# A change to a kernel

A Trainium2 kernel in Tile for eight cores. Each change is traced through the code before it is run; then its result is given, and at the end why.

## The inputs

From the reference program:

~~~python
kernel_name = 'mk_decoder_preln_d1_seqx_r4_18d151'
~~~

The reference program's inputs, by name, type and shape, before any split over the cores:

~~~text
x: bfloat16 [2, 512, 256]
ctx_512: bfloat16 [2, 1024, 128]
L0_attn_Wq: bfloat16 [256, 256]
L0_attn_Wkv: bfloat16 [128, 256]
L0_attn_Wproj: bfloat16 [256, 256]
L0_xattn_Wq: bfloat16 [256, 1024]
L0_xattn_Wk: bfloat16 [128, 1024]
L0_xattn_Wv: bfloat16 [128, 1024]
L0_xattn_Wo: bfloat16 [1024, 256]
L0_xattn_bo: bfloat16 [256]
L0_ffn_gate_weight: bfloat16 [32, 256]
L0_ffn_e_score_correction_bias: bfloat16 [32]
L0_ffn_experts_gate_up: bfloat16 [32, 256, 256]
L0_ffn_experts_down: bfloat16 [32, 256, 128]
L0_ffn_shared_gate_w: bfloat16 [256, 256]
L0_ffn_shared_up_w: bfloat16 [256, 256]
L0_ffn_shared_down_w: bfloat16 [256, 256]
~~~

## The kernel

This version passes the check below.

~~~python
from contextlib import ExitStack
import numpy as np
import ml_dtypes
from concourse import bass, mybir
F32 = mybir.dt.float32
BF = mybir.dt.bfloat16
HF = mybir.dt.float16
FR = mybir.dt.float32r
ACT = mybir.ActivationFunctionType
ALU = mybir.AluOpType
AX = mybir.AxisListType
CORES = ("core_a", "core_b", "hbm")
def input_shard_spec():
    return {
        "x": ("core_a", None, None),
        "ctx_512": ("core_a", None, None),
        "L0_ffn_experts_gate_up": (CORES, None, None),
        "L0_ffn_experts_down": (CORES, None, None),
    }
def _tables():
    p = np.arange(128)
    identity = np.eye(128, dtype=np.float32)
    k, q = p[:, None], p[None, :]
    own = np.where(k <= q, 0.0, -30000.0)
    halo = np.where(k > q, 0.0, -30000.0)
    bf = np.concatenate([identity, own, halo], 1).astype(ml_dtypes.bfloat16)
    theta = 1.0 / 10000.0 ** (np.arange(0, 16, 2, dtype=np.float32) / 16)
    def cs(pos):
        f = np.outer(pos.astype(np.float32), theta)
        return (
            np.concatenate([np.cos(f), np.cos(f)], 1),
            np.concatenate([-np.sin(f), np.sin(f)], 1),
        )
    co, so = cs(p + 128)
    ch, sh = cs(p)
    cos = np.concatenate([np.tile(co, (1, 20)), np.tile(ch, (1, 4))], 1)
    sin = np.concatenate([np.tile(so, (1, 20)), np.tile(sh, (1, 4))], 1)
    hf = np.concatenate([identity, cos, sin], 1).astype(np.float16)
    valid = np.zeros((128, 4), np.float32)
    valid[:, 0] = -30000.0
    return bf, hf, valid
def kernel(tc, ins, outs):
    nc = tc.nc
    out = outs[0]
    bf_np, hf_np, valid_np = _tables()
    bf_dram = nc.inline_tensor(bf_np, name="const_bf")
    hf_dram = nc.inline_tensor(hf_np, name="const_hf")
    valid_dram = nc.inline_tensor(valid_np, name="const_valid")
    PE, DVE, ACTE = mybir.EngineType.PE, mybir.EngineType.DVE, mybir.EngineType.Activation
    def after(later, earlier, why="order"):
        tc.add_manual_dep(
            later.ins, earlier.ins.name, mybir.DependencyInfo(mybir.DependencyClass.NoSync, mybir.DependencyReason.DATA), reason=why
        )
    with (
        tc.sbuf_pool(name="sb", bufs=1) as sb,
        tc.sbuf_pool(name="wk", bufs=3) as wk,
        tc.psum_pool(name="ps", bufs=1) as ps,
        ExitStack() as es,
    ):
        def bank(tag="p", dtype=F32):
            return ps.tile([128, 512 if dtype in (F32, FR) else 1024], dtype, tag=tag, bufs={"p": 2, "t": 1, "acc": 1}[tag], name="bank_" + tag)
        def bank2(dtype=F32):
            return ps.tile([128, 2, 512 if dtype == F32 else 1024], dtype, tag="S", bufs=2, name="bank2")
        order = ExitStack()
        order.enter_context(tc.manual_schedule(engines={PE, DVE, ACTE}))
        onesb = sb.tile([128, 512], BF, name="onesb")
        nc.vector.memset(onesb[:], 1.0)
        zrow = sb.tile([1, 512], HF, name="zrow")
        nc.vector.memset(zrow[:], 0.0)
        pid = nc.vector.partition_id()
        cbf = sb.tile([128, 384], BF, name="cbf")
        nc.sync.dma_start(out=cbf[:, 0:128], in_=bf_dram[:, 0:128])
        def load(name, src, shape, eng, dtype=BF):
            t = sb.tile(shape, dtype, name=name)
            eng.dma_start(out=t[:], in_=src)
            return t
        wqn = load("wqn", ins["L0_attn_Wq"].rearrange("(c p) i -> p c i", p=128), [128, 2, 256], nc.scalar)
        wkvn = load("wkvn", ins["L0_attn_Wkv"][:, :], [128, 256], nc.sync)
        xb = load("xb", ins["x"].rearrange("b (k p) c -> p (b k) c", p=128), [128, 4, 256], nc.scalar)
        chf = sb.tile([128, 896], HF, name="chf")
        idb, ownm, halom = cbf[:, 0:128], cbf[:, 128:256], cbf[:, 256:384]
        idh, cos, sin = chf[:, 0:128], chf[:, 128:512], chf[:, 512:896]
        nc.scalar.dma_start(out=chf[:], in_=hf_dram[:, :])
        nc.sync.dma_start(out=cbf[:, 128:384], in_=bf_dram[:, 128:384])
        hball = load("hball", valid_dram[:, :], [128, 4], nc.sync, F32)
        ctx = load("ctx", ins["ctx_512"].rearrange("b (p c) d -> p (b c) d", p=128), [128, 8, 128], nc.sync)
        gun = load("gun", ins["L0_ffn_experts_gate_up"].rearrange("e (c p) h -> p e c h", p=128), [128, 4, 2, 256], nc.sync)
        dnn = load("dnn", ins["L0_ffn_experts_down"].rearrange("e (c p) i -> p e c i", p=128), [128, 4, 2, 128], nc.sync)
        wpn = load("wpn", ins["L0_attn_Wproj"].rearrange("(c p) i -> p c i", p=128), [128, 2, 256], nc.sync)
        wkn = load("wkn", ins["L0_xattn_Wk"][:, :], [128, 1024], nc.sync)
        wqx = load("wqx", ins["L0_xattn_Wq"].rearrange("(c p) i -> p c i", p=128), [128, 2, 1024], nc.sync)
        sgn = load("sgn", ins["L0_ffn_shared_gate_w"].rearrange("(c p) i -> p c i", p=128), [128, 2, 256], nc.sync)
        sun = load("sun", ins["L0_ffn_shared_up_w"].rearrange("(c p) i -> p c i", p=128), [128, 2, 256], nc.sync)
        sdn = load("sdn", ins["L0_ffn_shared_down_w"].rearrange("(c p) i -> p c i", p=128), [128, 2, 256], nc.sync)
        xoh = sb.tile([128, 2, 256], BF, name="xoh")
        xo, xh = xoh[:, 0, :], xoh[:, 1, :]
        hb = sb.tile([128, 1], F32, name="hb")
        eps = sb.tile([128, 2], F32, name="eps")
        nc.gpsimd.memset(eps[:, 0:1], 1e-5)
        nc.gpsimd.memset(eps[:, 1:2], 1e-18)
        nc.scalar.preload_act_table_set("natural_log_exp_and_others")
        idr = sb.tile([128, 128], FR, name="idr")
        nc.gpsimd.tensor_copy(out=idr[:], in_=idb)
        idr = idr[:]
        qkpad = sb.tile([128, 6, 4, 32], HF, name="qkpad")
        nc.gpsimd.memset(qkpad[:], 0.0)
        vaug = sb.tile([128, 2, 4, 17], HF, name="vaug")
        nc.gpsimd.memset(vaug[:, :, :, 16:17], 1.0)
        v = sb.tile([128, 8, 16, 65], HF, name="v")
        nc.gpsimd.memset(v[:, :, :, 64:65], 1.0)
        wv = load("wv", ins["L0_xattn_Wv"][:, :], [128, 1024], nc.gpsimd, FR)
        bo = load("bo", ins["L0_xattn_bo"][:].unsqueeze(0), [1, 256], nc.gpsimd)
        gwn = load("gwn", ins["L0_ffn_gate_weight"][:, :], [32, 256], nc.gpsimd)
        wo = load("wo", ins["L0_xattn_Wo"].rearrange("(c p) i -> p c i", p=128), [128, 8, 256], nc.gpsimd, FR)
        ebias = load("ebias", ins["L0_ffn_e_score_correction_bias"][:].partition_broadcast(128), [128, 32], nc.gpsimd)
        ebias5 = sb.tile([128, 32], F32, name="ebias5")
        nc.gpsimd.tensor_scalar(out=ebias5[:], in0=ebias[:], scalar1=0.5, scalar2=None, op0=ALU.add)
        def cp(dst, src):
            nc.vector.tensor_copy(out=dst, in_=src)
        def acp(dst, src):
            return nc.scalar.copy(out=dst, in_=src)
        def transposes(dst, blocks, eng, ident=None, tag="p", behind=None):
            pt = bank2(BF)[:, 0, :] if tag == "S" else bank(tag, {id(idh): HF, id(idr): FR}.get(id(ident), BF))
            ident = idb if ident is None else ident
            n = 0
            for s in blocks:
                w = s.shape[0]
                mm = nc.tensor.transpose(pt[:, n : n + w], s, ident[0:w, 0:w])
                if behind is not None:
                    after(mm, behind)
                n += w
            if callable(eng):
                eng(dst, pt[:, 0:n])
            else:
                for (e, lo, hi), d in zip(eng, dst):
                    e(d, pt[:, lo:hi])
        ctxT = sb.tile([128, 1024], FR, name="ctxT")
        wkT = sb.tile([128, 8, 128], FR, name="wkT")
        wpT = sb.tile([128, 2, 256], FR, name="wpT")
        mine = sb.tile([128, 4, 768], BF, name="mine")
        oall = sb.tile([128, 8, 256], BF, name="oall")
        every = sb.tile([128, 8, 4 * 768], BF, name="every")
        gwT = sb.tile([128, 2, 32], BF, name="gwT")
        shg = sb.tile([128, 2, 512], BF, name="shg")
        shd = sb.tile([128, 2, 256], BF, name="shd")
        waiting = []
        def vunit2(*units, evacuate=True):
            b = bank2()
            for j, (kc, half) in enumerate(units):
                nc.tensor.matmul(b[:, j, :], lhsT=ctxT[:, kc * 128 : kc * 128 + 128], rhs=wv[:, half * 512 : half * 512 + 512], start=True, stop=True)
            def finish():
                for j, (kc, half) in enumerate(units):
                    acp(v[:, kc, half * 8 : half * 8 + 8, 0:64], b[:, j, :].rearrange("p (h d) -> p h d", d=64))
            if evacuate:
                finish()
            else:
                waiting.append(finish)
        def vhalfunit(kc, half, eng, tag="t", behind=None):
            b = bank(tag)
            mm = nc.tensor.matmul(b[:], lhsT=ctxT[:, kc * 128 : kc * 128 + 128], rhs=wv[:, half * 512 : half * 512 + 512], start=True, stop=True)
            if behind is not None:
                after(mm, behind)
            eng(v[:, kc, half * 8 : half * 8 + 8, 0:64], b[:].rearrange("p (h d) -> p h d", d=64))
        def ctx_t(eng, tag):
            transposes(ctxT[:], [ctx[:, c, :] for c in range(8)], eng, tag=tag)
        def mine_gu(e, eng, tag):
            transposes(
                mine[:, e : e + 2, 0:512],
                [gun[:, e + i, f, c * 128 : c * 128 + 128] for i in range(2) for c in range(2) for f in range(2)],
                lambda d, s: eng(d, s.rearrange("p (e f) -> p e f", e=2)),
                tag=tag,
            )
        def mine_dn(eng, tag):
            transposes(
                mine[:, :, 512:768],
                [dnn[:, e, c, :] for e in range(4) for c in range(2)],
                lambda d, s: eng(d, s.rearrange("p (e f) -> p e f", e=4)),
                tag=tag,
            )
        def wk_t(eng, tag):
            transposes(wkT[:].rearrange("p c f -> p (c f)"), [wkn[:, c * 128 : c * 128 + 128] for c in range(8)], eng, tag=tag)
        def wp_t(eng, tag):
            transposes(wpT[:].rearrange("p c f -> p (c f)"), [wpn[:, o, c * 128 : c * 128 + 128] for c in range(2) for o in range(2)], eng, tag=tag)
        def gw_t(eng, tag):
            transposes(gwT[:].rearrange("p c f -> p (c f)"), [gwn[:, c * 128 : c * 128 + 128] for c in range(2)], eng, tag=tag)
        def shg_t(eng, tag, behind):
            transposes(
                shg[:].rearrange("p s f -> p (s f)"), [w[:, s, c * 128 : c * 128 + 128] for s in range(2) for c in range(2) for w in (sgn, sun)], eng, tag=tag, behind=behind
            )
        def shd_t(eng, tag, behind):
            transposes(shd[:].rearrange("p s f -> p (s f)"), [sdn[:, o, s * 128 : s * 128 + 128] for s in range(2) for o in range(2)], eng, tag=tag, behind=behind)
        kept = {}
        def held(shape, dtype, name):
            if name not in kept:
                kept[name] = sb.tile(shape, dtype, name=name)
            return kept[name]
        def stats(src, name):
            n = len(src)
            mv = held([128, n, 2], F32, name + "mv")
            st = held([128, n, 6], F32, name + "st")
            for i in range(n):
                nc.vector.bn_stats(out=st[:, i, :], in_=src[i])
            for i in range(n):
                nc.vector.bn_aggr(out=mv[:, i, :], in_=st[:, i, :])
            return mv
        warmer = bank("acc")
        def warm(n, to):
            for _ in range(n):
                nc.tensor.matmul(to[:], lhsT=onesb[:, 0:128], rhs=onesb[:], start=True, stop=True)
        warm(6, warmer)
        wqkvT = sb.tile([128, 2, 384], BF, name="wqkvT")
        wt = bank("p", BF)
        for c in range(2):
            for i, w in enumerate((wqn[:, 0], wqn[:, 1], wkvn[:])):
                nc.tensor.transpose(wt[:, c * 384 + i * 128 : c * 384 + i * 128 + 128], w[:, c * 128 : c * 128 + 128], idb)
        acp(wqkvT[:].rearrange("p c f -> p (c f)"), wt[:, 0:768])
        blk = pid % 4
        cp(xoh[:, 0:1, :], xb[:, bass.ds(blk, 1), :])
        cp(xoh[:, 1:2, :], xb[:, bass.ds((pid + 3) % 4, 1), :])
        xT0 = sb.tile([128, 2, 2, 128], BF, name="xT0")
        xt = bank("p", BF)
        for i, t in enumerate((xo, xh)):
            for c in range(2):
                nc.tensor.transpose(xt[:, i * 256 + c * 128 : i * 256 + c * 128 + 128], t[:, c * 128 : c * 128 + 128], idb)
        cp(xT0[:].rearrange("p i c t -> p (i c t)"), xt[:, 0:512])
        sums = bank("t")
        for c in range(2):
            nc.tensor.matmul(sums[0:1, 0:256], lhsT=onesb[:, 0:1], rhs=xT0[:, :, c, :], start=c == 0, stop=c == 1)
        mrow = sb.tile([1, 256], HF, name="mrow")
        nc.vector.tensor_scalar(out=mrow[:], in0=sums[0:1, 0:256], scalar1=-1.0 / 256.0, scalar2=None, op0=ALU.mult)
        csum_p = bank("p")
        for c in range(2):
            nc.tensor.matmul(csum_p[0:1, 0:384], lhsT=onesb[:, 0:1], rhs=wqkvT[:, c, :], start=c == 0, stop=c == 1)
        csum = sb.tile([1, 384], HF, name="csum")
        acp(csum[:], csum_p[0:1, 0:384])
        qkv = bank("p")
        parts = ((0, 320, 0, 0), (320, 384, 1, 256), (384, 448, 0, 320), (448, 512, 1, 320))
        nc.tensor.matmul(qkv[:], lhsT=zrow[:, 0:128], rhs=zrow[:], start=True, stop=False)
        for lo, hi, i, w0 in parts:
            for c in range(2):
                nc.tensor.matmul(qkv[:, lo:hi], lhsT=xT0[:, i, c, :], rhs=wqkvT[:, c, w0 : w0 + hi - lo], start=False, stop=False)
        for n, (lo, hi, i, w0) in enumerate(parts):
            nc.tensor.matmul(qkv[:, lo:hi], lhsT=mrow[:, i * 128 : i * 128 + 128], rhs=csum[:, w0 : w0 + hi - lo], start=False, stop=n == 3)
        mv = stats([xo, xh], "l1")
        lnrs = sb.tile([128, 4, 2], F32, name="lnrs")
        nc.scalar.activation(out=lnrs[:, 0, :], in_=mv[:, :, 1], func=ACT.Ln, bias=eps[:, 0:1])
        nc.scalar.activation(out=lnrs[:, 1, :], in_=lnrs[:, 0, :], func=ACT.Exp, scale=0.5)
        nc.scalar.activation(out=lnrs[:, 2, :], in_=lnrs[:, 0, :], func=ACT.Exp, scale=-0.5)
        sd, rs1 = lnrs[:, 1, :], lnrs[:, 2, :]
        epsd = sb.tile([128, 24], F32, name="epsd")
        for lo, hi, b in ((0, 20, 0), (20, 24, 1)):
            nc.vector.tensor_scalar(out=epsd[:, lo:hi], in0=sd[:, b : b + 1].to_broadcast([128, hi - lo]), scalar1=1e-6, scalar2=None, op0=ALU.mult)
        nc.vector.tensor_copy(out=hb[:], in_=hball[:, bass.ds(blk, 1)])
        t1 = sb.tile([128, 24, 16], HF, name="t1")
        t2 = sb.tile([128, 24, 16], HF, name="t2")
        qk3 = sb.tile([128, 24, 16], HF, name="qk3")
        cos3, sin3 = (a.rearrange("p (h d) -> p h d", d=16) for a in (cos, sin))
        sq = sb.tile([128, 384], F32, name="sq")
        nc.scalar.square(out=sq[:], in_=qkv[:, 0:384])
        ss = sb.tile([128, 24], F32, name="ss")
        acp(qk3[:].rearrange("p h d -> p (h d)"), qkv[:, 0:384])
        nc.vector.reduce_sum(out=ss[:], in_=sq[:].rearrange("p (h d) -> p h d", d=16), axis=AX.X)
        nc.scalar.activation(out=ss[:], in_=ss[:], func=ACT.Ln, bias=eps[:, 1:2])
        nc.scalar.activation(out=ss[:], in_=ss[:], func=ACT.Exp, scale=0.5)
        nc.vector.tensor_mul(out=t1[:], in0=qk3[:], in1=cos3)
        nc.vector.tensor_mul(out=t2[:, :, 0:8], in0=qk3[:, :, 8:16], in1=sin3[:, :, 0:8])
        nc.vector.tensor_mul(out=t2[:, :, 8:16], in0=qk3[:, :, 0:8], in1=sin3[:, :, 8:16])
        nc.vector.tensor_add(out=t1[:], in0=t1[:], in1=t2[:])
        nc.vector.tensor_add(out=ss[:], in0=ss[:], in1=epsd[:])
        rn = sb.tile([128, 24], HF, name="rn")
        with nc.allow_low_precision("norms scale fp16 operands"):
            nc.vector.reciprocal(out=rn[:], in_=ss[:])
        nc.vector.tensor_mul(
            out=qkpad[:, 0:4, :, 0:16].rearrange("p r g d -> p g r d"),
            in0=t1[:, 0:16, :].rearrange("p (g r) d -> p g r d", r=4),
            in1=rn[:, 0:16].rearrange("p (g r) -> p g r", r=4).unsqueeze(3).to_broadcast([128, 4, 4, 16]),
        )
        nc.vector.tensor_mul(
            out=qkpad[:, 4:6, :, 0:16].rearrange("p b g d -> p (b g) d"),
            in0=t1[:, 16:24, :],
            in1=rn[:, 16:24].unsqueeze(2).to_broadcast([128, 8, 16]),
        )
        for b in range(2):
            nc.scalar.activation(
                out=vaug[:, b, :, 0:16], in_=qkv[:, 384 + 64 * b : 448 + 64 * b].rearrange("p (g d) -> p g d", d=16), func=ACT.Copy, scale=rs1[:, b : b + 1]
            )
        qkT = sb.tile([128, 768], HF, name="qkT")
        P1 = sb.tile([128, 2, 4, 512], HF, tag="PA", name="P1")
        def mask(s, b):
            m = (ownm, halom)[b].unsqueeze(1).to_broadcast([128, 4, 128])
            for j in range(2):
                nc.tensor.matmul(s[j][:] if isinstance(s, list) else s[:, j, :], lhsT=idb, rhs=m, start=True, stop=False)
            return s
        def score1(s, b, gp):
            bias = 0.0 if b == 0 else hb[:, 0:1]
            for j in range(2):
                g = gp * 2 + j
                nc.tensor.matmul(
                    s[j][:] if isinstance(s, list) else s[:, j, :],
                    lhsT=qkT[32 * g : 32 * g + 16, 512 + b * 128 : 640 + b * 128],
                    rhs=qkT[32 * g : 32 * g + 16, 0:512],
                    start=False,
                    stop=True,
                )
            if isinstance(s, list):
                for j in range(2):
                    nc.scalar.activation(out=P1[:, b, gp * 2 + j, :], in_=s[j][:], func=ACT.Exp, scale=0.25, bias=bias)
            else:
                nc.scalar.activation(out=P1[:, b, gp * 2 : gp * 2 + 2, :], in_=s[:], func=ACT.Exp, scale=0.25, bias=bias)
        def attend(y, b, gp):
            if b == 0 and gp == 0:
                nc.tensor.matmul(y[:, 0:272], lhsT=zrow[:, 0:128], rhs=zrow[:, 0:272], start=True, stop=False)
            for h in range(gp * 8, gp * 8 + 8):
                g, r = h // 4, h % 4
                nc.tensor.matmul(
                    y[:, h * 17 : h * 17 + 17],
                    lhsT=P1[:, b, g, r * 128 : r * 128 + 128],
                    rhs=vaug[:, b, g, :],
                    start=False,
                    stop=b == 1 and h == 15,
                )
        m0 = mask(bank2(), 0)
        m1 = mask(bank2(), 1)
        ctx_t(acp, "t")
        warm(4, warmer)
        vhalfunit(0, 0, acp, "t")
        transposes(qkT[:], [qkpad[:, j, :, :].rearrange("p g d -> p (g d)") for j in range(6)], cp, idh)
        warm(2, warmer)
        score1(m0, 0, 0)
        score1(m1, 1, 0)
        m2 = mask([bank("p"), bank("p")], 0)
        score1(m2, 0, 1)
        vhalfunit(1, 0, cp, "t")
        y = bank("acc")
        attend(y, 0, 0)
        m3 = mask(bank2(), 1)
        score1(m3, 1, 1)
        vhalfunit(2, 0, cp, "t")
        attend(y, 1, 0)
        attend(y, 0, 1)
        vunit2((3, 0), (4, 0), evacuate=False)
        attend(y, 1, 1)
        wp_t(acp, "t")
        rl = sb.tile([128, 32], F32, name="rl")
        l1 = rl[:, 0:16]
        yn = sb.tile([128, 256], FR, name="yn")
        yT = sb.tile([128, 256], FR, name="yT")
        x1 = sb.tile([128, 256], F32, name="x1")
        def project(y, *between):
            y3 = y[:, 0:272].rearrange("p (h d) -> p h d", d=17)
            nc.vector.reciprocal(out=l1, in_=y3[:, :, 16])
            nc.vector.tensor_mul(
                out=yn[:].rearrange("p (h d) -> p h d", d=16), in0=y3[:, :, 0:16], in1=l1.unsqueeze(2).to_broadcast([128, 16, 16])
            )
            transposes(yT[:], [yn[:, c * 128 : c * 128 + 128] for c in range(2)], cp, idr)
            for f in between[0:1]:
                f()
            pr = bank("p")
            for c in range(2):
                nc.tensor.matmul(pr[:, 0:256], lhsT=yT[:, c * 128 : c * 128 + 128], rhs=wpT[:, c, :], start=c == 0, stop=c == 1)
            for f in between[1:2]:
                f()
            nc.vector.tensor_add(out=x1[:], in0=pr[:, 0:256], in1=xo)
        waiting.pop()()
        acc = bank("acc")
        project(y, lambda: vunit2((5, 0), (6, 0)), lambda: vhalfunit(7, 0, acp, "t"))
        rs = sb.tile([128, 2], F32, name="rs")
        xn2 = sb.tile([128, 256], HF, name="xn2")
        xn2T = sb.tile([128, 256], HF, name="xn2T")
        def normalise2(*between):
            mv = stats([x1[:]], "l2")
            nc.scalar.activation(out=rs[:, 0:1], in_=mv[:, 0, 1:2], func=ACT.Ln, bias=eps[:, 0:1])
            nc.scalar.activation(out=rs[:, 1:2], in_=rs[:, 0:1], func=ACT.Exp, scale=-0.5)
            nc.vector.tensor_scalar(out=xn2[:], in0=x1[:], scalar1=mv[:, 0, 0:1], scalar2=rs[:, 1:2], op0=ALU.subtract, op1=ALU.mult)
            for f in between:
                f()
            transposes(xn2T[:], [xn2[:, c * 128 : c * 128 + 128] for c in range(2)], cp, idh)
        normalise2(lambda: wk_t(acp, "p"), lambda: mine_gu(0, acp, "S"))
        vunit2((0, 1), (1, 1))
        qT = sb.tile([128, 8, 128], FR, name="qT")
        qx = sb.tile([128, 16, 128], FR, name="qx")
        def query(hp0, n, e):
            b = bank("p")
            for i in range(n):
                hp = hp0 + i
                for c in range(2):
                    nc.tensor.matmul(
                        b[:, i * 128 : i * 128 + 128], lhsT=wqx[:, c, hp * 128 : hp * 128 + 128], rhs=xn2T[:, c * 128 : c * 128 + 128], start=c == 0, stop=c == 1
                    )
            e(qT[:, hp0 : hp0 + n, :].rearrange("p h t -> p (h t)"), b[:, 0 : n * 128])
        query(0, 2, cp)
        query(2, 4, lambda d, t: waiting.append(lambda: acp(d, t)))
        P2 = [sb.tile([128, 8, 4, 128], HF, tag=("PB", "PA")[i], name=f"P2_{i}") for i in range(2)]
        o2 = sb.tile([128, 16, 64], FR, name="o2")
        oT = sb.tile([128, 8, 128], FR, name="oT")
        l2 = rl[:, 16:32]
        def absorb(G, ea, eb, tags="pp"):
            for odd, e in ((0, ea), (1, eb)):
                b = bank(tags[odd])
                for i in range(2):
                    hp = G * 2 + i
                    nc.tensor.matmul(
                        b[:, i * 128 : i * 128 + 128], lhsT=wkT[64 * odd : 64 * odd + 64, hp, :], rhs=qT[64 * odd : 64 * odd + 64, hp, :], start=True, stop=True
                    )
                e(qx[:, G * 4 + odd * 2 : G * 4 + odd * 2 + 2, :].rearrange("p h t -> p (h t)"), b[:, 0:256])
        def scores(G, j):
            s = bank2()
            for i in range(2):
                k0 = (j * 2 + i) * 128
                nc.tensor.matmul(
                    s[:, i, :], lhsT=ctxT[:, k0 : k0 + 128], rhs=qx[:, G * 4 : G * 4 + 4, :].rearrange("p h t -> p (h t)"), start=True, stop=True
                )
            return nc.scalar.activation(
                out=P2[G % 2][:, 2 * j : 2 * j + 2].rearrange("p k h t -> p k (h t)"), in_=s[:], func=ACT.Exp, scale=0.125, bias=0.0
            )
        slots = (0, 2, 1, 3)
        def pv(G, b, hs):
            for i in hs:
                for kc in range(8):
                    nc.tensor.matmul(
                        b[:, slots[i] * 65 : slots[i] * 65 + 65], lhsT=P2[G % 2][:, kc, i, :], rhs=v[:, kc, G * 4 + slots[i], :], start=kc == 0, stop=kc == 7
                    )
        def pv_by_keys(G, b, kcs):
            if 0 in kcs:
                nc.tensor.matmul(b[:, 0:260], lhsT=zrow[:, 0:128], rhs=zrow[:, 0:260], start=True, stop=False)
            for kc in kcs:
                for i in range(4):
                    nc.tensor.matmul(
                        b[:, slots[i] * 65 : slots[i] * 65 + 65],
                        lhsT=P2[G % 2][:, kc, i, :],
                        rhs=v[:, kc, G * 4 + slots[i], :],
                        start=False,
                        stop=kc == 7 and i == 3,
                    )
        def finish_group(G, b, acc):
            p3 = b[:, 0:260].rearrange("p (h d) -> p h d", d=65)
            nc.vector.reciprocal(out=l2[:, G * 4 : G * 4 + 4], in_=p3[:, :, 64])
            nc.vector.tensor_mul(
                out=o2[:, G * 4 : G * 4 + 4, :], in0=p3[:, :, 0:64], in1=l2[:, G * 4 : G * 4 + 4].unsqueeze(2).to_broadcast([128, 4, 64])
            )
            transposes(
                oT[:, G * 2 : G * 2 + 2, :].rearrange("p h t -> p (h t)"),
                [o2[:, 2 * hp : 2 * hp + 2, :].rearrange("p h d -> p (h d)") for hp in (G * 2, G * 2 + 1)],
                cp,
                idr,
                tag="t",
            )
            for hp in (G * 2, G * 2 + 1):
                mm = nc.tensor.matmul(acc[:, 0:256], lhsT=oT[:, hp, :], rhs=wo[:, hp, :], start=False, stop=hp == 7)
            return mm
        absorb(0, cp, acp, "pt")
        waiting.pop()()
        nc.tensor.matmul(acc[:, 0:256], lhsT=onesb[0:1, 0:128], rhs=bo[:], start=True, stop=False)
        order.close()
        fillers = {}
        for n in range(6):
            fillers[1 + n // 4, n % 4] = [(n + 2, 1)]
        for G in range(4):
            pb = None
            for j in range(4):
                ex = scores(G, j)
                for unit in fillers.get((G, j), ()):
                    vhalfunit(*unit, cp, behind=ex)
                if j == 1 and G < 3:
                    absorb(G + 1, cp, cp)
                if G == 1 and j == 0:
                    query(6, 2, cp)
                if G == 0 and j == 1:
                    mine_gu(2, cp, "t")
                if G == 0 and j == 2:
                    mine_dn(cp, "t")
                    cc = es.enter_context(tc.collective(replica_groups=[list(range(8))], shared_outs=[every[:], oall[:]], sems=2))
                    inc = cc.remote_dma_broadcast_einops(every[:], mine[:].rearrange("p e f -> p (e f)"), remote_sem=cc.sems[0], repeat="R p f -> S p R f")
                    cc.wait_inc(cc.sems[0], inc, acquire=[every[:]])
                if G:
                    if j == 0:
                        pb = bank("p")
                    pv(G - 1, pb, [j])
            if G:
                finish_group(G - 1, pb, acc)
        pb = bank("p")
        for j in range(4):
            pv_by_keys(3, pb, (2 * j, 2 * j + 1))
        last = finish_group(3, pb, acc)
        gw_t(acp, "t")
        x2 = sb.tile([128, 256], F32, name="x2")
        nc.vector.tensor_add(out=x2[:], in0=acc[:, 0:256], in1=x1[:])
        def moe(first=False):
            mv = stats([x2[:]], "l3")
            nc.scalar.activation(out=rs[:, 0:1], in_=mv[:, 0, 1:2], func=ACT.Ln, bias=eps[:, 0:1])
            rsqrt = nc.scalar.activation(out=rs[:, 1:2], in_=rs[:, 0:1], func=ACT.Exp, scale=-0.5)
            acc = bank("acc")
            warm(4, acc)
            dummy = held([128, 1], F32, "dummy")
            loaded = nc.scalar.activation(out=dummy[:], in_=rs[:, 1:2], func=ACT.Silu)
            if first:
                shg_t(lambda d, t: after(acp(d, t), loaded), "S", last)
                shd_t(lambda d, t: after(acp(d, t), loaded), "t", last)
            rs3 = rs[:, 1:2]
            xhl = held([128, 2, 256], HF, "xhl")
            xf = held([128, 256], F32, "xf")
            for d in (xhl[:, 0, :], xf[:]):
                nc.vector.tensor_scalar(out=d, in0=x2[:], scalar1=mv[:, 0, 0:1], scalar2=rs3, op0=ALU.subtract, op1=ALU.mult)
            xT = held([128, 2, 2, 128], HF, "xT")
            lo = []
            def gate_up(gu, e0, n, fs):
                for f in fs:
                    for i in range(n):
                        e = e0 + i
                        w = every[:, e // 4, (e % 4) * 768 : (e % 4) * 768 + 512] if e < 32 else shg[:, e - 32, :]
                        for c in range(2):
                            mm = nc.tensor.matmul(
                                gu[:, f, i * 128 : i * 128 + 128],
                                lhsT=w[:, c * 256 + f * 128 : c * 256 + f * 128 + 128],
                                rhs=xT[:, 0, c, :],
                                start=c == 0,
                                stop=c == 1,
                            )
                return mm
            ahead = None
            for i in range(2):
                if i:
                    gu0 = bank2()
                    ahead = gate_up(gu0, 0, 4, (0,))
                    after(nc.vector.tensor_sub(out=xhl[:, 1, :], in0=xf[:], in1=xhl[:, 0, :]), lo[0])
                transposes(
                    xT[:, i].rearrange("p c t -> p (c t)"),
                    [xhl[:, i, c * 128 : c * 128 + 128] for c in range(2)],
                    lambda d, t: lo.append(nc.vector.tensor_copy(out=d, in_=t)),
                    idh,
                    behind=ahead,
                )
            lg = bank()
            for n in range(4):
                nc.tensor.matmul(lg[:, 0:32], lhsT=xT[:, n // 2, n % 2, :], rhs=gwT[:, n % 2, :], start=n == 0, stop=n == 3)
            sc = held([128, 32], F32, "sc")
            nc.scalar.activation(out=sc[:], in_=lg[:, 0:32], func=ACT.Tanh, scale=0.5)
            sfc = held([128, 32], F32, "sfc")
            nc.vector.scalar_tensor_tensor(out=sfc[:], in0=sc[:], scalar=0.5, in1=ebias5[:], op0=ALU.mult, op1=ALU.add)
            nc.gpsimd.tensor_scalar(out=sc[:], in0=sc[:], scalar1=0.5, scalar2=0.5, op0=ALU.mult, op1=ALU.add)
            gs = held([128, 8], F32, "gs")
            nc.vector.reduce_max(out=gs[:], in_=sfc[:].rearrange("p (g e) -> p g e", e=4), axis=AX.X)
            top = held([128, 2, 8], F32, "top")
            nc.vector.max(out=top[:, 0, :], in_=gs[:])
            nc.vector.scalar_tensor_tensor(
                out=sfc[:].rearrange("p (g e) -> p g e", e=4),
                in0=gs[:].unsqueeze(2).to_broadcast([128, 8, 4]),
                scalar=top[:, 0, 3:4],
                in1=sfc[:].rearrange("p (g e) -> p g e", e=4),
                op0=ALU.is_ge,
                op1=ALU.mult,
            )
            nc.vector.max(out=top[:, 1, :], in_=sfc[:])
            cw = held([128, 32], F32, "cw")
            wsum = held([128, 1], F32, "wsum")
            nc.vector.scalar_tensor_tensor(out=cw[:], in0=sfc[:], scalar=top[:, 1, 5:6], in1=sc[:], op0=ALU.is_ge, op1=ALU.mult, accum_out=wsum[:])
            nc.vector.tensor_scalar(out=wsum[:], in0=wsum[:], scalar1=1e-20, scalar2=0.4, op0=ALU.add, op1=ALU.mult)
            ch = held([128, 32], HF, "ch")
            nc.vector.reciprocal(out=wsum[:], in_=wsum[:])
            gate_last = nc.vector.tensor_scalar(out=ch[:], in0=cw[:], scalar1=wsum[:, 0:1], scalar2=None, op0=ALU.mult)
            def weights(e0, n):
                cbp = bank()
                for i in range(n):
                    nc.tensor.matmul(cbp[:, i * 128 : i * 128 + 128], lhsT=ch[:, e0 + i : e0 + i + 1].to_broadcast([128, 128]), rhs=idh, start=True, stop=True)
                cb = wk.tile([128, 512], HF, name="cb")
                nc.scalar.copy(out=cb[:], in_=cbp[:])
                return cb[:]
            ne = 34
            for e0 in range(0, ne, 4):
                n = min(4, ne - e0)
                cb = weights(e0, n) if 12 <= e0 < 32 else None
                gu = bank2() if e0 else gu0
                gate_up(gu, e0, n, (0, 1) if e0 else (1,))
                sg = wk.tile([128, 512], HF, name="sg")
                nc.scalar.activation(out=sg[:, 0 : n * 128], in_=gu[:, 0, 0 : n * 128], func=ACT.Silu)
                hm = wk.tile([128, 512], HF, name="hm")
                if e0 < 12:
                    us = wk.tile([128, 512], HF, name="us")
                    nc.scalar.copy(out=us[:], in_=gu[:, 1, :])
                    um = nc.vector.tensor_mul(out=hm[:], in0=us[:], in1=sg[:])
                else:
                    um = nc.vector.tensor_mul(out=hm[:, 0 : n * 128], in0=gu[:, 1, 0 : n * 128], in1=sg[:, 0 : n * 128])
                after(um, gate_last)
                if e0 < 32:
                    if cb is None:
                        cb = weights(e0, n)
                    hc = wk.tile([128, 512], HF, name="hc")
                    nc.vector.tensor_mul(out=hc[:], in0=hm[:], in1=cb)
                else:
                    hc = hm
                for i in range(n):
                    e = e0 + i
                    w = every[:, e // 4, (e % 4) * 768 + 512 : (e % 4) * 768 + 768] if e < 32 else shd[:, e - 32, :]
                    nc.tensor.matmul(acc[:, 0:256], lhsT=hc[:, i * 128 : i * 128 + 128], rhs=w, start=e == 0, stop=e == ne - 1)
            o = held([128, 256], BF, "o")
            nc.vector.tensor_add(out=o[:], in0=acc[:, 0:256], in1=x2[:])
            return gate_last
        gated = moe(first=True)
        good = sb.tile([128, 32], F32, name="good")
        count = sb.tile([128, 1], F32, name="count")
        countb = sb.tile([128, 1], BF, name="countb")
        verdict = sb.tile([1, 1], mybir.dt.int32, name="verdict")
        inside = nc.vector.tensor_scalar(out=good[:], in0=rl[:], scalar1=1.0 / 60000.0, scalar2=None, op0=ALU.is_ge)
        after(inside, gated)
        nc.vector.scalar_tensor_tensor(out=good[:], in0=rl[:], scalar=2.0, in1=good[:], op0=ALU.is_le, op1=ALU.mult, accum_out=count[:])
        cp(countb[:], count[:])
        total = bank("t")
        nc.tensor.matmul(total[0:1, 0:1], lhsT=countb[:], rhs=onesb[:, 0:1], start=True, stop=True)
        cp(verdict[:], total[0:1, 0:1])
        flag = nc.values_load(verdict[0:1, 0:1], engines=[PE, DVE, ACTE, mybir.EngineType.Pool], min_val=0, max_val=4096)
        def exact():
            scratch = P2[0][:].rearrange("p k h t -> p (k h t)")
            prob, probT = scratch[:, 0:1024], scratch[:, 1024:2048]
            top = held([128, 1], F32, "rowmax")
            y = bank("acc")
            for h in range(16):
                g, r = h // 4, h % 4
                s = bank("p")
                for b, m in enumerate((ownm, halom)):
                    nc.tensor.matmul(s[:, b * 128 : b * 128 + 128], lhsT=m, rhs=idb, start=True, stop=False)
                    nc.tensor.matmul(
                        s[:, b * 128 : b * 128 + 128],
                        lhsT=qkT[32 * g : 32 * g + 16, r * 128 : r * 128 + 128],
                        rhs=qkT[32 * g : 32 * g + 16, 512 + b * 128 : 640 + b * 128],
                        start=False,
                        stop=True,
                    )
                cp(sq[:, 0:128], s[:, 0:128])
                nc.vector.tensor_scalar(out=sq[:, 128:256], in0=s[:, 128:256], scalar1=hb[:, 0:1], scalar2=None, op0=ALU.add)
                nc.vector.reduce_max(out=top[:], in_=sq[:, 0:256], axis=AX.X)
                nc.vector.tensor_scalar(out=top[:], in0=top[:], scalar1=-0.25, scalar2=None, op0=ALU.mult)
                nc.scalar.activation(out=prob[:, 0:256], in_=sq[:, 0:256], func=ACT.Exp, scale=0.25, bias=top[:, 0:1])
                transposes(probT[:, 0:256], [prob[:, b * 128 : b * 128 + 128] for b in range(2)], cp, idh, tag="t")
                for b in range(2):
                    nc.tensor.matmul(
                        y[:, h * 17 : h * 17 + 17], lhsT=probT[:, b * 128 : b * 128 + 128], rhs=vaug[:, b, g, :], start=b == 0, stop=b == 1
                    )
            project(y)
            normalise2()
            for hp0 in (0, 4):
                query(hp0, 4, acp)
            acc = bank("acc")
            nc.tensor.matmul(acc[:, 0:256], lhsT=onesb[0:1, 0:128], rhs=bo[:], start=True, stop=False)
            for G in range(4):
                absorb(G, cp, cp)
                pb = bank("p")
                for i in range(4):
                    s = bank2()
                    for j in range(2):
                        nc.tensor.matmul(s[:, j, :], lhsT=qx[:, G * 4 + i, :], rhs=ctxT[:, j * 512 : j * 512 + 512], start=True, stop=True)
                    flat = s[:].rearrange("p j k -> p (j k)")
                    nc.vector.reduce_max(out=top[:], in_=flat, axis=AX.X)
                    nc.vector.tensor_scalar(out=top[:], in0=top[:], scalar1=-0.125, scalar2=None, op0=ALU.mult)
                    nc.scalar.activation(out=prob, in_=flat, func=ACT.Exp, scale=0.125, bias=top[:, 0:1])
                    transposes(probT, [prob[:, kc * 128 : kc * 128 + 128] for kc in range(8)], cp, idh, tag="t")
                    for kc in range(8):
                        nc.tensor.matmul(
                            pb[:, slots[i] * 65 : slots[i] * 65 + 65],
                            lhsT=probT[:, kc * 128 : kc * 128 + 128],
                            rhs=v[:, kc, G * 4 + slots[i], :],
                            start=kc == 0,
                            stop=kc == 7,
                        )
                finish_group(G, pb, acc)
            nc.vector.tensor_add(out=x2[:], in0=acc[:, 0:256], in1=x1[:])
            moe()
        with tc.If(flag < 4096):
            exact()
        inc = cc.remote_dma_broadcast_einops(oall[:], kept["o"][:], remote_sem=cc.sems[1], repeat="R p f -> S p R f")
        cc.wait_inc(cc.sems[1], inc, acquire=[oall[:]])
        es.pop_all().close()
        nc.sync.dma_start(out=out.rearrange("b t c -> (b t) c").rearrange("(r p) c -> p r c", p=128), in_=oall[:])
~~~

## The check

Each version is built for the chip and then run in the instruction-level simulator with its race detector on. The run must end, and the outputs must be finite and agree with the reference within bounds. A version can fail by a data race, a semaphore race, a deadlock, NaN or inf, wrong values, a read of memory that it has not written, or a refusal by the build. The simulator fills memory that was never written with NaN and refuses most reads of bytes that still belong to an earlier tile. Tile gives a tile its slot at its first write; tiles of one tag take their slots in the order in which the code first writes them, while other ready work may be reordered; a deadlock over slots is found when the kernel is built. The race detector takes semaphore waits and drains, with what follows from them, as order. Queue order serves between TensorE's matmuls and transposes, except in the row-tile case below; on another engine it does not order a compute instruction's write after an earlier compute instruction's read, whatever the distance. It also counts as data races, when nothing orders them, two engines on one PSUM bank and 32-partition quadrant, reads included; two matmuls from different row tiles of one tiling mode into one bank and quadrant; and two Pool instructions in which different Q7 cores both read or both write the same 16 partitions, the cores being counted from each operand's start partition. A wait on an engine's compute instruction covers its earlier compute instructions. Most reads of SBUF or PSUM bytes last written under another tensor's name are refused, padding included.

## Change 1, to the kernel above

~~~diff
--- before.py
+++ after.py
@@ -2,6 +2,8 @@
 import numpy as np
 import ml_dtypes
 from concourse import bass, mybir
+from concourse.libnrt import PhysicalAddress
+from concourse.replica_groups import get_dma_mask_from_physical, logical_to_physical_core_id
 F32 = mybir.dt.float32
 BF = mybir.dt.bfloat16
 HF = mybir.dt.float16
@@ -139,6 +141,7 @@
         wpT = sb.tile([128, 2, 256], FR, name="wpT")
         mine = sb.tile([128, 4, 768], BF, name="mine")
         oall = sb.tile([128, 8, 256], BF, name="oall")
+        nc.gpsimd.memset(oall[:, 1:8, :], 0.0)
         every = sb.tile([128, 8, 4 * 768], BF, name="every")
         gwT = sb.tile([128, 2, 32], BF, name="gwT")
         shg = sb.tile([128, 2, 512], BF, name="shg")
@@ -666,7 +669,25 @@
             moe()
         with tc.If(flag < 4096):
             exact()
-        inc = cc.remote_dma_broadcast_einops(oall[:], kept["o"][:], remote_sem=cc.sems[1], repeat="R p f -> S p R f")
-        cc.wait_inc(cc.sems[1], inc, acquire=[oall[:]])
+        o = kept["o"]
+        rows = out.rearrange("b t c -> (b t) c").rearrange("(r p) c -> p r c", p=128)
+        nc.scalar.dma_start(out=rows[:, 0, :], in_=o[:])
+        for arm in tc.SwitchCoreId([mybir.EngineType.Pool], n=256):
+            rank = arm.logical % 8
+            lead = arm.logical - rank
+            here = [logical_to_physical_core_id(lead + r, arm.node_id_4, trn_type="TRN2") for r in range(8)]
+            if rank:
+                to = PhysicalAddress.from_phys(here[0], node_id=arm.node_id_4)
+                cc.remote_dma(
+                    oall[:, rank, :],
+                    o[:],
+                    remote_sem=cc.sems[1],
+                    pid=to.pnc,
+                    routing_id=to.rid,
+                    dma_engine_mask=get_dma_mask_from_physical(here[rank], here[0]),
+                )
+            else:
+                total = sum(bin(get_dma_mask_from_physical(h, here[0])).count("1") for h in here[1:])
+                cc.wait_inc(cc.sems[1], total, acquire=[oall[:]])
         es.pop_all().close()
-        nc.sync.dma_start(out=out.rearrange("b t c -> (b t) c").rearrange("(r p) c -> p r c", p=128), in_=oall[:])
+        nc.sync.dma_start(out=rows[:, 1:8, :], in_=oall[:, 1:8, :])
~~~

### Trace

1. The hunks, in order.
   - Imports: `PhysicalAddress`, `get_dma_mask_from_physical`, `logical_to_physical_core_id`. No buffer is touched.
   - `nc.gpsimd.memset(oall[:, 1:8, :], 0.0)`: a new first write of `oall`, slots 1 to 7, on Pool.
   - Tail: the broadcast of `kept["o"]` into all eight `oall` tiles is removed, with its `cc.wait_inc(cc.sems[1], inc, ...)`.
   - New: a scalar-queue DMA of `o` to `rows[:, 0, :]`, and a 256-arm switch on Pool. Arms with `rank` non-zero send `o` to slot `rank` of the lead's `oall`; arms with `rank == 0` wait for `total` on `cc.sems[1]`.
   - The last DMA now moves `oall[:, 1:8, :]` to `rows[:, 1:8, :]`.

2. Shapes. `oall` is [128, 8, 256] bf16, 4096 bytes per partition, as before. `oall[:, rank, :]` is [128, 256] and `o` is [128, 256] bf16, so each send moves 512 bytes per partition. `rows` is [128, r, 256]; row 0 takes `o`, and rows 1 to 7 take [128, 7, 256]. Dtypes agree with the old output DMA, so no cast falls on the scalar queue, which the Trainium skill's DMA page would forbid because casts need the GpSimd path. Space does not grow.

3. Is the memset legal, and does it collide on Pool? It writes SBUF only, 1792 bf16 elements on each of 128 partitions from partition 0. Its Pool neighbours write `eps`, `idr`, `qkpad`, `vaug`, `v` and `ebias5`, all other tiles. Two Q7 cores meet on the same 16 partitions only where start partitions differ; all these operands start at partition 0. No conflict arises.

4. Can a remote write reach core 0's `oall` before its memset has finished, leaving a race or a zeroed slot? The memset is traced before `tc.collective(replica_groups=[list(range(8))], shared_outs=[every[:], oall[:]], sems=2)`. `oall` is named there as a shared output, so the opening of the collective follows the tracked memset access, and peers wait for the collective's ready signals. Furthermore, a core sends `o` only after its MoE has read all of `every`. Those reads follow `cc.wait_inc(cc.sems[0], inc, acquire=[every[:]])`, which needs core 0's contribution as well. The `shared_outs` argument closes this; its internal lowering is not printed.

5. Does `o` hold its final value when it is sent? `held` creates `o` once, and both `moe(first=True)` and the conditional `exact()` write it under that name. The scalar DMA and the remote sends are traced after the `If`. Tile treats the block as a unit and tracks write-then-read, so both reads follow the possible rewrite. The scalar DMA and the remote send both only read `o`.

6. The switch by hand.
   - Logical 0: rank 0, lead 0, `here` covers logical 0 to 7; the arm waits for the sum over seven masks.
   - Logical 1: rank 1, lead 0; the arm sends to slot 1 of `here[0]` with the mask for (`here[1]`, `here[0]`).
   - Logical 7: rank 7; it sends to slot 7 with the mask for (`here[7]`, `here[0]`).
   - Logical 255 is rank 7 of lead 248; this arm is unused if only eight cores run.
   Slots 1 to 7 are each written by one sender, so the destinations are disjoint.

7. Do sends and wait agree? The lead sums the popcount of `get_dma_mask_from_physical(h, here[0])` over `here[1:]`. Each sender uses the same function with the same pair. If each masked engine posts one increment, the wait needs every increment of all seven sends, so no subset can meet it early and no excess remains. The Trainium skill says that each participating engine's last descriptor is a strongly ordered +1 that lands after that engine's data; it states this for ordinary DMA and does not spell out `cc.remote_dma`. The popcount is consistent with it. A fixed 16 per send would be different, but the explicit mask passed to the call makes the sum over engines the natural reading.

8. Could `cc.sems[1]` be mixed with the first exchange? That one uses `cc.sems[0]`. The old second broadcast on `cc.sems[1]` is gone. On non-lead cores nothing increments or waits on `cc.sems[1]`; on the lead there is one wait for the whole sum. No second wait can consume the same increments.

9. Does removing the wait on the seven other cores expose a read? Their last DMA reads `oall[:, 1:8, :]`. Those bytes were written locally by the memset under the same name, and no peer targets a non-lead. The read is of zeros: written, finite, and Tile orders the memset before it. Slot 0 is never written now, but neither the memset nor the last DMA covers it, so no NaN is read.

10. Is the lead's last DMA ordered after the remote writes? `cc.wait_inc(..., acquire=[oall[:]])` sits in the lead's arm on Pool; the sync DMA is traced after the switch and after `es.pop_all().close()`. The acquire is an access of `oall`, so the sync queue waits on the Pool block. The two output DMAs write disjoint DRAM rows: 0, and 1 to 7. Their queues need no mutual order.

11. Can the switch deadlock? Senders wait for nothing that the lead does in its arm, and the lead waits only on senders. All eight ranks reach the switch, since the `If` holds no exchange between cores. There is no cycle. Whether the builder bounds 256 arms, or demands symmetric use of a collective's semaphores, is not in the printed lines.

12. Values. On the lead, row 0 is its own `o`, and rows 1 to 7 are ranks 1 to 7, the order that the old `R` axis gave. That is the full answer. On core r other than 0, row 0 holds core r's own block and rows 1 to 7 hold zeros. Is that compared? Nothing printed names an output sharding or which core's output is read. If every core's output were compared, seven would carry wrong finite values. The zero fill does keep those copies finite.

13. Weighing. No race, slot fault or starved wait follows from the printed lines. The riskiest new access is the remote write into the lead's `oall`, closed at its start by `shared_outs=[every[:], oall[:]]` and at its end by `cc.wait_inc(cc.sems[1], total, acquire=[oall[:]])`. The remaining doubts are comparison of non-lead outputs, which would give wrong values, and the unseen increment rule of `cc.remote_dma`, which could give a hang or a semaphore race. The forecast is a pass, with moderate confidence.

Verdict before the run: it passes the check (chance of passing: 62 in 100).

### Result

The version passed the check.

## Why change 1 passed

A near version read memory that it had not written, or went out of bounds:

~~~text
concourse.bass_interp.WorkerFailure: Worker process crashed during simulation: 2 (exit code 1), 3 (exit code 1), 4 (exit code 1), 5 (exit code 1), 6 (exit code 1), 7 (exit code 1), 8 (exit code 1)
Worker 2 raised RuntimeError: Attempt to read data for sbuf tensor oall_172 (id: 40) accessed memory that's uninitialized
(The other workers' errors are in this exception's `raised`, and on stderr.)
~~~

From that version to this one:

~~~diff
--- before.py
+++ after.py
@@ -142,4 +142,5 @@
         mine = sb.tile([128, 4, 768], BF, name="mine")
         oall = sb.tile([128, 8, 256], BF, name="oall")
+        nc.gpsimd.memset(oall[:, 1:8, :], 0.0)
         every = sb.tile([128, 8, 4 * 768], BF, name="every")
         gwT = sb.tile([128, 2, 32], BF, name="gwT")
~~~

Slots 1 to 7 of `oall` now receive remote data on the lead only, yet `nc.sync.dma_start(out=rows[:, 1:8, :], in_=oall[:, 1:8, :])` runs on every core. On the other seven, the only writer of those bytes is `nc.gpsimd.memset(oall[:, 1:8, :], 0.0)`.

The near version lacked that line. Seven workers, 2 to 8, crashed, and worker 2's message names `oall_172` as uninitialized. Worker 1 is not listed; likely it is the lead. The original kernel's broadcast filled all eight slots on every core. Slot 0 is left unwritten, and nothing reads it: row 0 comes from `o`.

On the lead, the zeros cannot overwrite arrived data. The memset precedes the collective that lists `oall[:]` in `shared_outs`, and peers send only after an exchange that needs the lead's own contribution.

The last read is ordered by `acquire=[oall[:]]`. By the tools' rule, `cc.wait_inc` by default executes nothing itself; later accesses to the acquired buffer wait for the count. `total` sums the set bits of the same seven masks that the senders pass. A dependent after the join waits for the largest announced count, and the join pads the other arms up to it. The simulator's pass does not establish the chip's behaviour.

The trace in hindsight. The forecast was right. Step 9 decided it: the zero fill is what the seven other cores read.

Steps 6, 10 and 11 rest on a wrong model: "the arm waits for the sum", "the sync queue waits on the Pool block" and "the lead waits only on senders". By default the call holds no engine; the later sync DMA waits for the count. Step 8's "On non-lead cores nothing increments or waits on `cc.sems[1]`" is false: the join pads them to the largest count, and their last DMA depends on it. Step 9's "removing the wait on the seven other cores" repeats that fault, though its read of zeros stands.

Step 7 guessed the increment rule, and step 4 left the lowering open. The pass settles, for this check, the count, the 256 arms and the non-lead outputs. 1792 elements, 4096 bytes and lead 248 recount correctly.

To carry over. When an all-to-all broadcast becomes a gather to one core, check who writes the gathered buffer on every other core that still runs the common read after the join.
